# A change to a kernel

A Trainium2 kernel in raw Bass. Each change is traced through the code before it is run; then its result is given, and at the end why.

## The inputs

From the reference program:

~~~python
kernel_name = 'mk_seq_postln_d1_jaxref_r8_1f2560'
_drawn_inputs = setup_inputs
def setup_inputs(seed: int=0):
    np.random.seed(seed)
    _w = jnp.asarray
    def _L0_attn_setup():
        import jax, jax.numpy as jnp
        import numpy as np
        import math
        NUM_HEADS = 16
        key = jax.random.key(seed)
        ks = jax.random.split(key, 5)
        B, S, D = (2, 256, 256)
        scale = 1.0 / math.sqrt(D)
        return {'x': jax.random.normal(ks[0], (B, S, D), dtype=jnp.float32), 'Wq': jax.random.normal(ks[1], (D, D), dtype=jnp.float32) * scale, 'Wk': jax.random.normal(ks[2], (D, D), dtype=jnp.float32) * scale, 'Wv': jax.random.normal(ks[3], (D, D), dtype=jnp.float32) * scale, 'Wp': jax.random.normal(ks[4], (D, D), dtype=jnp.float32) * scale}
    _L0_attn_in = _L0_attn_setup()
    def _L0_ffn_setup():
        import jax, jax.numpy as jnp
        import numpy as np
        H, I, E, K = (256, 96, 8, 2)
        NUM_LOADED = 8
        key = jax.random.key(seed)
        ks = jax.random.split(key, 5)
        scale = 0.02
        return {'hidden_states': jax.random.normal(ks[0], (2, 128, H), dtype=jnp.float32), 'router_w': jax.random.normal(ks[1], (E, H), dtype=jnp.float32) * scale, 'gate_w': jax.random.normal(ks[2], (E, I, H), dtype=jnp.float32) * scale, 'up_w': jax.random.normal(ks[3], (E, I, H), dtype=jnp.float32) * scale, 'down_w': jax.random.normal(ks[4], (E, H, I), dtype=jnp.float32) * scale}
    _L0_ffn_in = _L0_ffn_setup()
    _d = {'L0_attn_x': _L0_attn_in['x'], 'L0_attn_Wq': _L0_attn_in['Wq'], 'L0_attn_Wk': _L0_attn_in['Wk'], 'L0_attn_Wv': _L0_attn_in['Wv'], 'L0_attn_Wp': _L0_attn_in['Wp'], 'L0_ffn_router_w': _L0_ffn_in['router_w'], 'L0_ffn_gate_w': _L0_ffn_in['gate_w'], 'L0_ffn_up_w': _L0_ffn_in['up_w'], 'L0_ffn_down_w': _L0_ffn_in['down_w']}
    _x0 = _d['L0_attn_x']
    _d['L0_attn_x'] = jax.random.normal(jax.random.fold_in(jax.random.key(seed), 1), (2, 512, 256), dtype=_x0.dtype)
    del _x0
    return _d
def setup_inputs(seed=0):
    import zlib
    import numpy as np
    out = dict(_drawn_inputs(seed))
    spreads = {}
    factors = {'L0_ffn_router_w': 8.0,
     'L0_ffn_gate_w': 7.777,
     'L0_ffn_up_w': 7.713,
     'L0_ffn_down_w': 7.692}
    for name, (base, spread) in spreads.items():
        noise = np.random.default_rng([zlib.crc32(name.encode()), seed]).standard_normal(out[name].shape)
        drawn = base * np.exp(spread * noise) if base else spread * noise
        out[name] = jnp.asarray(drawn.astype(out[name].dtype))
    for name, factor in factors.items():
        out[name] = (out[name] * factor).astype(out[name].dtype)
    return out
~~~

## The kernel

This version passes the check below. Parts that the changes do not touch are left out, as marked.

~~~python
from contextlib import ExitStack
import concourse.bass as bass
from concourse import mybir
F32 = mybir.dt.float32
F32R = mybir.dt.float32r
BF16 = mybir.dt.bfloat16
U32 = mybir.dt.uint32
ALU = mybir.AluOpType
ACT = mybir.ActivationFunctionType
AX = mybir.AxisListType
P = 128
B, S, D = 2, 512, 256
H, HD = 16, 16
KC = D // P
NT = S // P
QH = 4
NQ = H // QH
G = B * NQ
E, I = 8, 96
EI = E * I
FC = EI // P
EPS = 1e-5
SCALE = HD ** -0.5
MASKED = -1e30
STACK = 4 * HD
MAXROW = 96
SLOTS = 3
SEG = [0, 512, 896, 1152]
PTW = 1280
VW = 32
UNITS1 = [(3, [h]) for h in range(4)] + [(2, [h]) for h in range(4)] + [(1, [0, 1]), (1, [2, 3]), (0, [0, 1, 2, 3])]
UNITS2 = [(3 - t, hs) for t, hs in UNITS1]
NU = len(UNITS1)
CONSTS = 7 + 2 * SLOTS
CONSTS_ALL = CONSTS + E + 7
MASK_AFTER = [4, 8, 10, 11]
def make_plan():
    plan = [("PROJ", 0, n) for n in range(4)] + [("V", 0, n) for n in range(4)]
    first = [("S1", 0, u) for u in range(NU)] + [("NM", 0, 0)]
    rest = [("PROJ", 1, n) for n in range(4)] + [("V", 1, n) for n in range(4)]
    while rest or first:
        plan += first[:2]
        plan += rest[:1]
        first, rest = first[2:], rest[1:]
    for i in range(G + 1):
        extra = []
        if i == NQ + 1:
            extra = [("OTR", 0, 0), ("OTR", 0, 1), ("Y", 0, 0), ("Y", 0, 1), ("LN1", 0, 0), ("XT", 0, 0), ("XT", 0, 1),
                     ("RL", 0, 0), ("RT", 0, 0), ("RC", 0, 0)]
        for u in range(NU):
            if i + 1 < G:
                plan.append(("S1", i + 1, u))
            if i >= 1 and u in (0, 2, 4, 6):
                plan.append(("PV", i - 1, u // 2))
            if i < G and u % 2:
                plan.append(("S2", i, u // 2))
            if extra and u >= 1:
                plan.append(extra.pop(0))
        if i >= 1:
            plan.append(("OC", i - 1, 0))
        if i + 1 < G:
            plan.append(("NM", i + 1, 0))
        if i < G:
            for u in range(5, NU):
                plan.append(("S2", i, u))
                if u == 7 and i >= 1:
                    plan.append(("OT", i - 1, 0))
        else:
            plan.append(("OT", i - 1, 0))
    late = [("OTR", 1, 0), ("OTR", 1, 1), ("Y", 1, 0), ("Y", 1, 1), ("LN1", 1, 0), ("XT", 1, 0), ("XT", 1, 1),
            ("RL", 1, 0), ("RT", 1, 0), ("RC", 1, 0)]
    for b in range(B):
        for c in range(FC):
            plan.append(("GU", b, c))
            if b == 0:
                plan += late[:2]
                late = late[2:]
            if c >= 1:
                plan.append(("DN", b, c - 1))
        plan.append(("DN", b, FC - 1))
        plan.append(("LN2", b, 0))
    return plan
PLAN = make_plan()
MISC = {s: n for n, s in enumerate([s for s in PLAN if s[0] in ("OT", "OTR", "Y", "XT", "RL", "RT", "RC")])}
PROJ_BANK = {s: n for n, s in enumerate([s for s in PLAN if s[0] in ("PROJ", "V")])}
def layer_kernel(nc, xT_d, x_d, wqkv_d, wp_d, wr_d, wgu_d, wd_d, out_d):
    with ExitStack() as ctx:
        def sb(name, shape, dt=F32):
            return ctx.enter_context(nc.sbuf_tensor(name, shape, dt))
        def sem(name):
            return ctx.enter_context(nc.semaphore(name))
        early = sb("early", [P, 14 * 256])
        xT = early[:, 0:KC * B * S].rearrange("p (k n) -> p k n", k=KC)
        wqkv = early[:, KC * B * S:].rearrange("p (w k n) -> p w k n", w=3, k=KC)
        gu_raw = early[:, 0:KC * 2 * EI].rearrange("p (k n) -> p k n", k=KC)
        wp = sb("wp", [P, KC, D])
        wd_raw = sb("wd_raw", [P, FC, D])
        wr_raw = sb("wr_raw", [P, KC, E])
# ... lines 99 to 101 left out
        gu_hi = qk[0][:, 0:3].rearrange("p a k n -> p (a k n)").rearrange("p (k n) -> p k n", k=KC)
        gu_lo = qk[1][:, 0:3].rearrange("p a k n -> p (a k n)").rearrange("p (k n) -> p k n", k=KC)
        vv = sb("vv", [P, B * NT, H, VW])
        stacks = sb("stacks", [P, SLOTS, 2, QH, S], F32R)
        flat = [stacks[:, n].rearrange("p a h n -> p (a h n)") for n in range(SLOTS)]
        h_hl = flat[0][:, 0:3 * 2 * S].rearrange("p (r a n) -> p r a n", r=3, a=2)
        wd_hl = flat[2][:, 0:2 * FC * D].rearrange("p (a c n) -> p a c n", a=2, c=FC)
        pt = sb("pt", [P, 2, QH, PTW])
        temps = pt[:, 0].rearrange("p h n -> p (h n)")
        silu_g = temps[:, 0:2 * S].rearrange("p (r n) -> p r n", r=2)
        gated = temps[:, 2 * S:4 * S].rearrange("p (r n) -> p r n", r=2)
        hidden = temps[:, 4 * S:6 * S].rearrange("p (r n) -> p r n", r=2)
        ot = sb("ot", [P, 2, S])
# ... lines 115 to 138 left out
        identb = sb("identb", [P, P], BF16)
        maskb = sb("maskb", [P, P], BF16)
        spread = attnT[0:2 * E].rearrange("p k n -> p (k n)")[:, 0:EI]
        spread_r = sb("spread_r", [2 * E, EI], F32R)
        iota_e = sb("iota_e", [P, E])
        eps = sb("eps", [P, 1])
        bank = [ctx.enter_context(nc.psum_tensor(f"bank{n}", [P, 512], F32)) for n in range(8)]
        s1_bank, s2_bank, pv_bank, nm_bank, misc = bank[0:2], bank[2:4], bank[4:6], bank[6], bank[7]
        proj_bank = bank[2:6]
        up_bank, gate_bank, coef_bank, y_bank = bank[0:2], bank[2:4], bank[4], bank[5:7]
        ld_xT = [sem(f"ld_xT{b}") for b in range(B)]
        ld_wqkv, ld_wp, ld_x, ld_wr, ld_gu, ld_wd = (sem(n) for n in ("ld_wqkv", "ld_wp", "ld_x", "ld_wr", "ld_gu", "ld_wd"))
        consts = sem("consts")
        pool_own = sem("pool_own")
        proj = sem("proj")
        qk_hi = sem("qk_hi")
        qk_lo = sem("qk_lo")
        v_done = sem("v_done")
        filled = [sem(f"filled{n}") for n in range(SLOTS)]
        s1 = sem("s1")
        s1_read = sem("s1_read")
        nm_t = sem("nm_t")
        nm_hi = sem("nm_hi_done")
        nm_lo = sem("nm_lo_done")
        nm_in = sem("nm_in")
        s2 = sem("s2")
        exp_done = sem("exp_done")
        masked = sem("masked")
        pv = sem("pv")
        ot_copied = sem("ot_copied")
# ... lines 169 to 180 left out
        th_done = sem("th_done")
        coef_done = sem("coef_done")
        coefT_done = sem("coefT_done")
        gu_split = sem("gu_split")
        wd_split = sem("wd_split")
        gate = sem("gate")
        up = sem("up")
        silu_done = sem("silu_done")
        gated_done = sem("gated_done")
        hid = sem("hid")
        hid_hi = sem("hid_hi")
# ... lines 192 to 195 left out
        block = ctx.enter_context(nc.Block())
        @block.sync
        def _(sp):
            for b in range(B):
                sp.dma_start(xT[:, :, b * S:(b + 1) * S], xT_d[:, :, b * S:(b + 1) * S]).then_inc(ld_xT[b], 16)
                if b == 0:
                    sp.dma_start(wqkv, wqkv_d).then_inc(ld_wqkv, 16)
            sp.dma_start(x[:, :, :], x_d).then_inc(ld_x, 16)
            sp.dma_start(wp[:, :, :], wp_d).then_inc(ld_wp, 16)
            sp.dma_start(wr_raw[:, :, :], wr_d).then_inc(ld_wr, 16)
            sp.dma_start(wd_raw[:, :, :], wd_d).then_inc(ld_wd, 16)
            def fill(g):
                b, c, r = g // NQ, g % NQ // 2, 64 * (g % 2)
                sp.wait_ge(qk_lo, 4 * b + 2 * c + 2)
                sp.wait_ge(qk_hi, 4 * b + 2 * c + 2)
                if g >= SLOTS:
                    sp.wait_ge(s2, NU * (g - SLOTS + 1))
                for side, parts in ((0, (0, 1, 0, 1)), (1, (2, 2, 3, 3))):
                    for n, part in enumerate(parts):
                        sp.dma_start(stacks[HD * n:HD * n + HD, g % SLOTS, side, :, :].bitcast(F32),
                                     qk[b][r:r + 64, part, c, :].bitcast(F32)).then_inc(filled[g % SLOTS], 16)
            for step, g, u in PLAN:
                if step == "S1" and u == 0 and g == 0:
                    fill(0)
                if step == "V" and g == 1 and u == 0:
                    fill(1)
                    fill(2)
                if step == "NM":
                    sp.wait_ge(nm_hi, g + 1)
                    sp.wait_ge(nm_lo, g + 1)
                    for n in range(2):
                        sp.dma_start(stacks[MAXROW + n:MAXROW + n + 1, g % SLOTS, 1, :, :].bitcast(F32),
                                     nm[n][:, :].bitcast(F32)).then_inc(nm_in, 16)
                    if g == 0:
                        sp.wait_ge(proj, len(PROJ_BANK))
                        sp.dma_start(gu_raw, wgu_d).then_inc(ld_gu, 16)
                    if g >= 1 and g + 2 < G:
                        fill(g + 2)
                if step == "LN2":
                    sp.wait_ge(ln_done, 2 + g + 1)
                    sp.dma_start(out_d[:, g * NT:(g + 1) * NT, :], x[:, g * NT:(g + 1) * NT, :]).then_inc(stored, 16)
            sp.wait_ge(stored, 16 * B)
        @block.gpsimd
        def _(pool):
            made = 0
            def make(ins):
                nonlocal made
                made += 1
                ins.then_inc(consts, 1)
                pool.wait_ge(consts, made)
# ... lines 246 to 266 left out
            make(nc.gpsimd.tensor_copy(spread_r[:, :], spread[:, :]))
            pool.wait_ge(ld_wr, 16)
            make(nc.gpsimd.tensor_copy(wr[:, :, 0:E], wr_raw[:, :, :]))
            make(nc.gpsimd.tensor_tensor(wr[:, :, E:2 * E], wr_raw[:, :, :], wr[:, :, 0:E].bitcast(F32), ALU.subtract))
            assert made == CONSTS_ALL
            own = 0
            def split(hi, lo, raw, done):
                nonlocal own
                nc.gpsimd.tensor_copy(hi, raw).then_inc(pool_own, 1)
                own += 1
                pool.wait_ge(pool_own, own)
                nc.gpsimd.tensor_tensor(lo, raw, hi.bitcast(F32), ALU.subtract).then_inc(done, 1)
            for step, g, u in PLAN:
                if step == "S2" and u + 1 in MASK_AFTER:
                    j = MASK_AFTER.index(u + 1)
                    pool.wait_ge(exp_done, NU * g + u + 1)
                    v = pt[:, g % 2, :, SEG[j]:SEG[j] + P]
                    nc.gpsimd.affine_select(out=v, in_=v, compare_op=ALU.is_ge, fill=0.0, base=0,
                                            pattern=[[0, QH], [1, P]], channel_multiplier=-1).then_inc(masked, 1)
                    if g == 6 and j == 0:
                        pool.wait_ge(ld_gu, 16)
                        for n in range(SLOTS):
                            pool.wait_ge(filled[n], 128 * ((G - 1 - n) // SLOTS + 1))
                    if (g == 6 and j < 3) or (g == 7 and j < 3):
                        n = 3 * (g - 6) + j
                        for k in range(KC):
                            cols = slice(n * 256, n * 256 + 256)
                            split(gu_hi[:, k, cols], gu_lo[:, k, cols], gu_raw[:, k, cols], gu_split)
                    if g in (6, 7) and j == 3:
                        if g == 6:
                            pool.wait_ge(ld_wd, 16)
                        for c in range(3 * (g - 6), 3 * (g - 6) + 3):
                            split(wd_hl[:, 0, c, :], wd_hl[:, 1, c, :], wd_raw[:, c, :], wd_split)
                if step == "GU":
                    n = FC * g + u
                    pool.wait_ge(hid_hi, n + 1)
                    if n >= 3:
                        pool.wait_ge(down, n - 2)
                    nc.gpsimd.tensor_tensor(h_hl[:, n % 3, 1, :], hidden[:, n % 2, :], h_hl[:, n % 3, 0, :].bitcast(F32),
                                            ALU.subtract).then_inc(hid_lo, 1)
        @block.scalar
        def _(act):
            for step, g, u in PLAN:
                if step == "PROJ":
                    act.wait_ge(proj, PROJ_BANK[step, g, u] + 1)
                    nc.scalar.copy(qk[g][:, 2 * (u % 2), u // 2, :], proj_bank[PROJ_BANK[step, g, u] % 4][:, :]).then_inc(qk_hi, 1)
                elif step == "V":
                    act.wait_ge(proj, PROJ_BANK[step, g, u] + 1)
                    nc.scalar.copy(vv[:, g * NT + u, :, 0:HD],
                                   proj_bank[PROJ_BANK[step, g, u] % 4][:, 0:D].rearrange("p (h d) -> p h d", h=H)).then_inc(v_done, 1)
                elif step == "NM":
                    act.wait_ge(nm_t, g + 1)
                    if g >= 1:
                        act.wait_ge(nm_in, 32 * g)
                    nc.scalar.mul(nm[0][:, :], nm_bank[0:QH, :], -1.0).then_inc(nm_hi, 1)
                elif step == "S2":
                    j, heads = UNITS2[u]
                    w = S - P * j
                    n = NU * g + u
                    act.wait_ge(s2, n + 1)
                    if g >= 2 and u == 0:
                        act.wait_ge(pv, NT * (g - 1))
                    nc.scalar.activation(pt[:, g % 2, heads[0]:heads[-1] + 1, SEG[j]:SEG[j] + w],
                                         s2_bank[n % 2][:, 0:w * len(heads)].rearrange("p (h n) -> p h n", h=len(heads)),
                                         ACT.Exp, scale=SCALE).then_inc(exp_done, 1)
                elif step == "OC":
                    act.wait_ge(pv, NT * (g + 1))
                    if g >= 2:
                        act.wait_ge(m_full, MISC["OT", g - 2, 0] + 1)
                    nc.scalar.copy(ot[:, g % 2, :], pv_bank[g % 2][:, :]).then_inc(ot_copied, 1)
                elif step == "OTR":
                    act.wait_ge(m_full, MISC[step, g, u] + 1)
                    if g == 0 and u == 0:
                        act.wait_ge(consts, CONSTS_ALL)
                    nc.scalar.copy(attnT[:, u, :], misc[:, :]).then_inc(m_read, 1)
                elif step == "LN1":
                    act.wait_ge(stat_done, NT * (g + 1))
                    act.wait_ge(consts, CONSTS_ALL)
                    nc.scalar.activation(std[:, NT * g:NT * g + NT], mv[:, NT * g:NT * g + NT, 1], ACT.Sqrt,
                                         bias=eps[:, :]).then_inc(std_done, 1)
# ... lines 347 to 356 left out
                elif step == "RT":
                    act.wait_ge(gap_done, g + 1)
                    nc.scalar.activation(th[:, :], gap[:, :], ACT.Tanh, scale=0.5).then_inc(th_done, 1)
                elif step == "GU":
                    n = FC * g + u
                    act.wait_ge(gate, n + 1)
                    if n == 0:
                        act.wait_ge(pv, NT * G)
                    if n >= 2:
                        act.wait_ge(gated_done, n - 1)
                    nc.scalar.activation(silu_g[:, n % 2, :], gate_bank[n % 2][:, :], ACT.Silu).then_inc(silu_done, 1)
                    act.wait_ge(hid, n + 1)
                    if n >= 3:
                        act.wait_ge(down, n - 2)
                    nc.scalar.copy(h_hl[:, n % 3, 0, :], hidden[:, n % 2, :]).then_inc(hid_hi, 1)
        @block.vector
        def _(dve):
            own = 0
            def then(ins):
                nonlocal own
                own += 1
                ins.then_inc(dve_own, 1)
                dve.wait_ge(dve_own, own)
            def norm_stats(n):
                then(nc.vector.bn_stats(stats[:, n, :], x[:, n % (B * NT), :]))
                nc.vector.bn_aggr(mv[:, n, :], stats[:, n, :]).then_inc(stat_done, 1)
            def norm_apply(first, count):
                dve.wait_ge(std_done, first // NT + 1)
                then(nc.vector.reciprocal(rstd[:, first:first + NT], std[:, first:first + NT]))
                for n in range(first, first + NT):
                    t = n % (B * NT)
                    last = nc.vector.tensor_scalar(x[:, t, :], x[:, t, :], mv[:, n, 0:1], rstd[:, n:n + 1],
                                                   ALU.subtract, ALU.mult)
                last.then_inc(ln_done, 1)
            for step, g, u in PLAN:
                if step == "PROJ":
                    n = PROJ_BANK[step, g, u]
                    side = 2 * (u % 2)
                    dve.wait_ge(qk_hi, 4 * g + u + 1)
                    nc.vector.tensor_tensor(qk[g][:, side + 1, u // 2, :], proj_bank[n % 4][:, :],
                                            qk[g][:, side, u // 2, :].bitcast(F32), ALU.subtract).then_inc(qk_lo, 1)
                elif step == "S1":
                    t, heads = UNITS1[u]
                    w = P * (t + 1)
                    n = NU * g + u
                    dve.wait_ge(s1, n + 1)
                    nc.vector.tensor_reduce(mx[:, g % 2, t, heads[0]:heads[-1] + 1],
                                            s1_bank[n % 2][:, 0:w * len(heads)].rearrange("p (h n) -> p h n", h=len(heads)),
                                            AX.X, ALU.max).then_inc(s1_read, 1)
                elif step == "NM":
                    dve.wait_ge(nm_hi, g + 1)
                    nc.vector.scalar_tensor_tensor(out=nm[1][:, :], in0=nm_bank[0:QH, :], scalar=-1.0,
                                                   in1=nm[0][:, :].bitcast(F32), op0=ALU.mult,
                                                   op1=ALU.subtract).then_inc(nm_lo, 1)
                elif step == "OT":
                    m = misc[:, :].rearrange("p (t h c) -> p t h c", t=NT, h=QH)
                    dve.wait_ge(m_full, MISC[step, g, u] + 1)
                    if g == NQ:
                        dve.wait_ge(m_full, MISC["OTR", 0, 1] + 1)
# ... lines 416 to 483 left out
                elif step == "RC":
                    dve.wait_ge(m_full, MISC[step, g, u] + 1)
                    nc.vector.tensor_copy(coefT[:, g, :], misc[0:2 * E, :]).then_inc(coefT_done, 1)
                    dve.wait_ge(coefT_done, g + 1)
                    dve.sem_inc(m_read, 1)
                elif step == "GU":
                    n = FC * g + u
                    dve.wait_ge(silu_done, n + 1)
                    dve.wait_ge(up, n + 1)
                    nc.vector.tensor_tensor(gated[:, n % 2, :], up_bank[n % 2][:, :], silu_g[:, n % 2, :],
                                            ALU.mult).then_inc(gated_done, 1)
                    dve.wait_ge(gated_done, n + 1)
                    if n >= 2:
                        dve.wait_ge(hid_lo, n - 1)
                    nc.vector.tensor_tensor(hidden[:, n % 2, :], coef_bank[:, :], gated[:, n % 2, :],
                                            ALU.mult).then_inc(hid, 1)
        @block.tensor
        def _(pe):
            def misc_free(step):
                if MISC[step] >= 1:
                    pe.wait_ge(m_read, MISC[step])
            for step, g, u in PLAN:
                if step in ("PROJ", "V"):
                    n = PROJ_BANK[step, g, u]
                    if n == 0:
                        pe.wait_ge(ld_wqkv, 16)
                    if n == 0 or step == "PROJ" and g == 1 and u == 0:
                        pe.wait_ge(ld_xT[g], 16)
                    before = [s for s, m in PROJ_BANK.items() if m == n - 4]
                    if before and before[0][0] == "PROJ":
                        pe.wait_ge(qk_lo, 4 * before[0][1] + before[0][2] + 1)
                    elif before:
                        pe.wait_ge(v_done, 4 * before[0][1] + before[0][2] + 1)
                    for k in range(KC):
                        if step == "PROJ":
# ... lines 519 to 525 left out
                elif step == "S1":
# ... lines 527 to 529 left out
                    if u == 0:
                        pe.wait_ge(filled[g % SLOTS], 128 * (g // SLOTS + 1))
                    if n == 0:
                        pe.wait_ge(consts, CONSTS)
                    if n >= 2:
                        pe.wait_ge(s1_read, n - 1)
                    for m, h in enumerate(heads):
                        nc.tensor.matmul(s1_bank[n % 2][:, m * w:m * w + w], stacks[0:MAXROW, g % SLOTS, 1, h, t * P:t * P + P],
                                         stacks[0:MAXROW, g % SLOTS, 0, h, 0:w], start=True, stop=False)
                        last = nc.tensor.matmul(s1_bank[n % 2][:, m * w + w - P:m * w + w], identb[:, :], maskb[:, :],
                                                start=False, stop=True)
                    last.then_inc(s1, 1)
                elif step == "NM":
                    pe.wait_ge(s1_read, NU * (g + 1))
                    if g >= 1:
                        pe.wait_ge(nm_lo, g)
                    for t in range(NT):
                        last = nc.tensor.transpose(nm_bank[0:QH, t * P:t * P + P], mx[:, g % 2, t, :], ident[:, :])
                    last.then_inc(nm_t, 1)
                elif step == "S2":
                    j, heads = UNITS2[u]
                    w = S - P * j
                    n = NU * g + u
                    if u == 0:
                        pe.wait_ge(nm_in, 32 * (g + 1))
                    if n == 0:
                        pe.wait_ge(qk_lo, 8)
                        pe.wait_ge(v_done, 8)
                    if n >= 2:
                        pe.wait_ge(exp_done, n - 1)
                    for m, h in enumerate(heads):
                        last = nc.tensor.matmul(s2_bank[n % 2][:, m * w:m * w + w],
# ... lines 562 to 564 left out
                elif step == "PV":
                    j = u
                    pe.wait_ge(masked, NT * g + j + 1)
                    if g >= 2 and j == 0:
                        pe.wait_ge(ot_copied, g - 1)
                    for h in range(QH):
                        last = nc.tensor.matmul(pv_bank[g % 2][32 * h:32 * h + VW, j * P:S],
                                                vv[:, g // NQ * NT + j, g % NQ * QH + h, :],
                                                pt[:, g % 2, h, SEG[j]:SEG[j] + S - P * j],
                                                start=(j == 0), stop=(j == NT - 1))
                    last.then_inc(pv, 1)
                elif step == "OT":
                    misc_free((step, g, u))
                    pe.wait_ge(ot_copied, g + 1)
                    for t in range(NT):
                        last = nc.tensor.transpose(misc[:, t * P:t * P + P], ot[:, g % 2, t * P:t * P + P], ident[:, :])
# ... lines 581 to 623 left out
                elif step == "GU":
                    n = FC * g + u
                    if n == 0:
                        pe.wait_ge(gu_split, KC * 6)
                        pe.wait_ge(exp_done, NU * G)
                        pe.wait_ge(s1_read, NU * G)
                        pe.wait_ge(ot_copied, G)
                        pe.wait_ge(nm_lo, G)
                    if u == 0:
                        pe.wait_ge(x1T_done, KC * (g + 1))
                    if n >= 2:
                        pe.wait_ge(silu_done, n - 1)
                        pe.wait_ge(gated_done, n - 1)
                    for dst, col in ((gate_bank[n % 2], u * P), (up_bank[n % 2], EI + u * P)):
                        for k in range(KC):
                            for w, part in ((gu_lo, 0), (gu_hi, 1), (gu_hi, 0)):
                                last = nc.tensor.matmul(dst[:, :], w[:, k, col:col + P], x1T[:, part, g, k, :],
                                                        start=(k == 0 and w is gu_lo), stop=(k == KC - 1 and w is gu_hi and part == 0))
                        if dst is gate_bank[n % 2]:
                            last.then_inc(gate, 1)
                    if u == 0:
                        pe.wait_ge(coefT_done, g + 1)
                    if n >= 1:
                        pe.wait_ge(hid, n)
                    nc.tensor.matmul(coef_bank[:, :], spread_r[:, u * P:u * P + P], coefT[:, g, :],
                                     start=True, stop=True).then_inc(up, 1)
                elif step == "DN":
                    n = FC * g + u
                    pe.wait_ge(hid_hi, n + 1)
                    pe.wait_ge(hid_lo, n + 1)
                    if n == 0:
                        pe.wait_ge(wd_split, FC)
                    if u == 0 and g >= 1:
                        pe.wait_ge(y_read, 2 * g)
                    for t in range(NT):
                        for part, w in ((1, 0), (0, 1), (0, 0)):
# ... lines 660 to 664 left out
def kernel(L0_attn_x, L0_attn_Wq, L0_attn_Wk, L0_attn_Wv, L0_attn_Wp, L0_ffn_router_w, L0_ffn_gate_w, L0_ffn_up_w, L0_ffn_down_w):
# ... lines 666 to 668 left out
    def rows(a):
        return np.ascontiguousarray(a.reshape(-1, P, a.shape[1]).transpose(1, 0, 2))
    def by_group(w):
        return w.T.reshape(D, NQ, QH, HD).transpose(0, 1, 3, 2).reshape(D, D)
    x = np.asarray(L0_attn_x).reshape(B * S, D)
    wq, wk, wv, wp = (np.asarray(w) for w in (L0_attn_Wq, L0_attn_Wk, L0_attn_Wv, L0_attn_Wp))
    gate, up, down = (np.asarray(w) for w in (L0_ffn_gate_w, L0_ffn_up_w, L0_ffn_down_w))
# ... lines 676 to 683 left out
    aps = [nc.dram_tensor(n + "_dram", a.shape, mybir.dt.from_np(a.dtype), kind="ExternalInput").ap() for n, a in arrays.items()]
    out = nc.dram_tensor("out_dram", [P, B * NT, D], F32, kind="ExternalOutput").ap()
# ... lines 686 to 689 left out
~~~

## The check

Each version is built for the chip and then run in the instruction-level simulator with its race detector on. The run must end, and the outputs must be finite and agree with the reference within bounds. A version can fail by a data race, a semaphore race, a deadlock, NaN or inf, wrong values, a read of memory that it has not written, or a refusal by the build. The simulator fills memory that was never written with NaN and refuses most reads of bytes that still belong to an earlier tile.

## Change 1, to the kernel above

~~~diff
--- before.py
+++ after.py
@@ -34,51 +34,52 @@
 CONSTS = 7 + 2 * SLOTS
 CONSTS_ALL = CONSTS + E + 7
 MASK_AFTER = [4, 8, 10, 11]
+LEAD = NU + 5
+def chain(b):
+    return [("OTR", b, 0), ("OTR", b, 1), ("Y", b, 0), ("Y", b, 1), ("LN1", b, 0), ("XT", b, 0), ("XT", b, 1),
+            ("RL", b, 0), ("RT", b, 0), ("RC", b, 0)]
 def make_plan():
     plan = [("PROJ", 0, n) for n in range(4)] + [("V", 0, n) for n in range(4)]
-    first = [("S1", 0, u) for u in range(NU)] + [("NM", 0, 0)]
-    rest = [("PROJ", 1, n) for n in range(4)] + [("V", 1, n) for n in range(4)]
-    while rest or first:
-        plan += first[:2]
-        plan += rest[:1]
-        first, rest = first[2:], rest[1:]
-    for i in range(G + 1):
-        extra = []
-        if i == NQ + 1:
-            extra = [("OTR", 0, 0), ("OTR", 0, 1), ("Y", 0, 0), ("Y", 0, 1), ("LN1", 0, 0), ("XT", 0, 0), ("XT", 0, 1),
-                     ("RL", 0, 0), ("RT", 0, 0), ("RC", 0, 0)]
-        for u in range(NU):
-            if i + 1 < G:
-                plan.append(("S1", i + 1, u))
-            if i >= 1 and u in (0, 2, 4, 6):
-                plan.append(("PV", i - 1, u // 2))
-            if i < G and u % 2:
-                plan.append(("S2", i, u // 2))
-            if extra and u >= 1:
-                plan.append(extra.pop(0))
-        if i >= 1:
-            plan.append(("OC", i - 1, 0))
-        if i + 1 < G:
-            plan.append(("NM", i + 1, 0))
-        if i < G:
-            for u in range(5, NU):
-                plan.append(("S2", i, u))
-                if u == 7 and i >= 1:
-                    plan.append(("OT", i - 1, 0))
-        else:
-            plan.append(("OT", i - 1, 0))
-    late = [("OTR", 1, 0), ("OTR", 1, 1), ("Y", 1, 0), ("Y", 1, 1), ("LN1", 1, 0), ("XT", 1, 0), ("XT", 1, 1),
-            ("RL", 1, 0), ("RT", 1, 0), ("RC", 1, 0)]
-    for b in range(B):
-        for c in range(FC):
-            plan.append(("GU", b, c))
-            if b == 0:
-                plan += late[:2]
-                late = late[2:]
-            if c >= 1:
-                plan.append(("DN", b, c - 1))
-        plan.append(("DN", b, FC - 1))
-        plan.append(("LN2", b, 0))
+    second = [("PROJ", 1, n) for n in range(4)] + [("V", 1, n) for n in range(4)]
+    links = []
+    for s in range(G * NU + LEAD):
+        if s < G * NU:
+            plan.append(("S1", s // NU, s % NU))
+        if s % 2 and second:
+            plan.append(second.pop(0))
+        if s >= NU and s % NU == 0 and s <= G * NU:
+            plan.append(("NM", s // NU - 1, 0))
+        if s >= LEAD:
+            g, u = divmod(s - LEAD, NU)
+            plan.append(("S2", g, u))
+            if g >= 1 and u in (2, 4, 6, 8):
+                plan.append(("PV", g - 1, u // 2 - 1))
+            if g >= 1 and u == 9:
+                plan.append(("OC", g - 1, 0))
+            if g >= 1 and u == 10:
+                plan.append(("OT", g - 1, 0))
+                if g == NQ:
+                    links = chain(0)
+            if links and u % 2 and u < 10:
+                plan.append(links.pop(0))
+            if g in (1, 2, 3) and u in (1, 3, 5, 7):
+                plan.append(("GH", 0, 4 * (g - 1) + u // 2))
+    plan += links
+    links = chain(1)
+    plan += [("PV", G - 1, j) for j in range(NT)] + [("OC", G - 1, 0), ("GU", 0, 0), ("OT", G - 1, 0)]
+    n_links = {1: 2, 2: 3, 3: 0, 4: 3, 5: 1, 6: 0, 7: 1}
+    for n in range(1, B * FC + 3):
+        if n < B * FC:
+            plan.append(("GU", n // FC, n % FC))
+        for _ in range(n_links.get(n, 0)):
+            plan.append(links.pop(0))
+        if n - 1 < B * FC:
+            plan.append(("CB", (n - 1) // FC, (n - 1) % FC))
+        if 0 <= n - 2 < B * FC:
+            plan.append(("DN", (n - 2) // FC, (n - 2) % FC))
+            if (n - 2) % FC == FC - 1:
+                plan.append(("LN2", (n - 2) // FC, 0))
+    assert not links
     return plan
 PLAN = make_plan()
 MISC = {s: n for n, s in enumerate([s for s in PLAN if s[0] in ("OT", "OTR", "Y", "XT", "RL", "RT", "RC")])}
@@ -143,11 +144,16 @@
         iota_e = sb("iota_e", [P, E])
         eps = sb("eps", [P, 1])
         bank = [ctx.enter_context(nc.psum_tensor(f"bank{n}", [P, 512], F32)) for n in range(8)]
-        s1_bank, s2_bank, pv_bank, nm_bank, misc = bank[0:2], bank[2:4], bank[4:6], bank[6], bank[7]
-        proj_bank = bank[2:6]
-        up_bank, gate_bank, coef_bank, y_bank = bank[0:2], bank[2:4], bank[4], bank[5:7]
+        s1_bank, s2_bank, pv_bank, nm_bank, misc = bank[0:3], bank[3:5], bank[5], bank[6], bank[7]
+        proj_bank = bank[3:7]
+        ffn_bank, coef_bank, y_bank = bank[0:3], bank[6], bank[3:5]
+        def gate_bank(n):
+            return ffn_bank[2 * n % 3]
+        def up_bank(n):
+            return ffn_bank[(2 * n + 1) % 3]
         ld_xT = [sem(f"ld_xT{b}") for b in range(B)]
-        ld_wqkv, ld_wp, ld_x, ld_wr, ld_gu, ld_wd = (sem(n) for n in ("ld_wqkv", "ld_wp", "ld_x", "ld_wr", "ld_gu", "ld_wd"))
+        ld_wp, ld_x, ld_wr, ld_gu, ld_wd = (sem(n) for n in ("ld_wp", "ld_x", "ld_wr", "ld_gu", "ld_wd"))
+        ld_w = [sem(f"ld_w{n}") for n in "qkv"]
         consts = sem("consts")
         pool_own = sem("pool_own")
         proj = sem("proj")
@@ -181,10 +187,12 @@
         th_done = sem("th_done")
         coef_done = sem("coef_done")
         coefT_done = sem("coefT_done")
+        gu_hi_done = sem("gu_hi_done")
         gu_split = sem("gu_split")
         wd_split = sem("wd_split")
         gate = sem("gate")
         up = sem("up")
+        coefs = sem("coefs")
         silu_done = sem("silu_done")
         gated_done = sem("gated_done")
         hid = sem("hid")
@@ -196,14 +204,9 @@
         block = ctx.enter_context(nc.Block())
         @block.sync
         def _(sp):
-            for b in range(B):
-                sp.dma_start(xT[:, :, b * S:(b + 1) * S], xT_d[:, :, b * S:(b + 1) * S]).then_inc(ld_xT[b], 16)
-                if b == 0:
-                    sp.dma_start(wqkv, wqkv_d).then_inc(ld_wqkv, 16)
-            sp.dma_start(x[:, :, :], x_d).then_inc(ld_x, 16)
-            sp.dma_start(wp[:, :, :], wp_d).then_inc(ld_wp, 16)
-            sp.dma_start(wr_raw[:, :, :], wr_d).then_inc(ld_wr, 16)
-            sp.dma_start(wd_raw[:, :, :], wd_d).then_inc(ld_wd, 16)
+            sp.dma_start(xT[:, :, 0:S], xT_d[:, :, 0:S]).then_inc(ld_xT[0], 16)
+            sp.dma_start(wqkv[:, 0], wqkv_d[:, 0]).then_inc(ld_w[0], 16)
+            sp.dma_start(wqkv[:, 2], wqkv_d[:, 2]).then_inc(ld_w[2], 16)
             def fill(g):
                 b, c, r = g // NQ, g % NQ // 2, 64 * (g % 2)
                 sp.wait_ge(qk_lo, 4 * b + 2 * c + 2)
@@ -214,12 +217,15 @@
                     for n, part in enumerate(parts):
                         sp.dma_start(stacks[HD * n:HD * n + HD, g % SLOTS, side, :, :].bitcast(F32),
                                      qk[b][r:r + 64, part, c, :].bitcast(F32)).then_inc(filled[g % SLOTS], 16)
+            fill(0)
+            sp.dma_start(xT[:, :, S:2 * S], xT_d[:, :, S:2 * S]).then_inc(ld_xT[1], 16)
+            fill(1)
+            fill(2)
+            sp.dma_start(x[:, :, :], x_d).then_inc(ld_x, 16)
+            sp.dma_start(wp[:, :, :], wp_d).then_inc(ld_wp, 16)
+            sp.dma_start(wr_raw[:, :, :], wr_d).then_inc(ld_wr, 16)
+            sp.dma_start(wd_raw[:, :, :], wd_d).then_inc(ld_wd, 16)
             for step, g, u in PLAN:
-                if step == "S1" and u == 0 and g == 0:
-                    fill(0)
-                if step == "V" and g == 1 and u == 0:
-                    fill(1)
-                    fill(2)
                 if step == "NM":
                     sp.wait_ge(nm_hi, g + 1)
                     sp.wait_ge(nm_lo, g + 1)
@@ -229,8 +235,8 @@
                     if g == 0:
                         sp.wait_ge(proj, len(PROJ_BANK))
                         sp.dma_start(gu_raw, wgu_d).then_inc(ld_gu, 16)
-                    if g >= 1 and g + 2 < G:
-                        fill(g + 2)
+                if step == "S2" and u == NU - 1 and g + SLOTS < G:
+                    fill(g + SLOTS)
                 if step == "LN2":
                     sp.wait_ge(ln_done, 2 + g + 1)
                     sp.dma_start(out_d[:, g * NT:(g + 1) * NT, :], x[:, g * NT:(g + 1) * NT, :]).then_inc(stored, 16)
@@ -270,12 +276,7 @@
             make(nc.gpsimd.tensor_tensor(wr[:, :, E:2 * E], wr_raw[:, :, :], wr[:, :, 0:E].bitcast(F32), ALU.subtract))
             assert made == CONSTS_ALL
             own = 0
-            def split(hi, lo, raw, done):
-                nonlocal own
-                nc.gpsimd.tensor_copy(hi, raw).then_inc(pool_own, 1)
-                own += 1
-                pool.wait_ge(pool_own, own)
-                nc.gpsimd.tensor_tensor(lo, raw, hi.bitcast(F32), ALU.subtract).then_inc(done, 1)
+            pieces = [(k, slice(n * 256, n * 256 + 256)) for k in range(KC) for n in range(6)]
             for step, g, u in PLAN:
                 if step == "S2" and u + 1 in MASK_AFTER:
                     j = MASK_AFTER.index(u + 1)
@@ -283,21 +284,25 @@
                     v = pt[:, g % 2, :, SEG[j]:SEG[j] + P]
                     nc.gpsimd.affine_select(out=v, in_=v, compare_op=ALU.is_ge, fill=0.0, base=0,
                                             pattern=[[0, QH], [1, P]], channel_multiplier=-1).then_inc(masked, 1)
-                    if g == 6 and j == 0:
-                        pool.wait_ge(ld_gu, 16)
+                    if g == 5 and j == 0:
                         for n in range(SLOTS):
                             pool.wait_ge(filled[n], 128 * ((G - 1 - n) // SLOTS + 1))
-                    if (g == 6 and j < 3) or (g == 7 and j < 3):
-                        n = 3 * (g - 6) + j
-                        for k in range(KC):
-                            cols = slice(n * 256, n * 256 + 256)
-                            split(gu_hi[:, k, cols], gu_lo[:, k, cols], gu_raw[:, k, cols], gu_split)
-                    if g in (6, 7) and j == 3:
-                        if g == 6:
+                    if g >= 5:
+                        for k, cols in pieces[4 * (g - 5) + j:4 * (g - 5) + j + 1]:
+                            n = 4 * (g - 5) + j
+                            pool.wait_ge(gu_hi_done, n + 1)
+                            nc.gpsimd.tensor_tensor(gu_lo[:, k, cols], gu_raw[:, k, cols], gu_hi[:, k, cols].bitcast(F32),
+                                                    ALU.subtract).then_inc(gu_split, 1)
+                    if g >= 6 and j >= 1:
+                        c = 3 * (g - 6) + j - 1
+                        if c == 0:
                             pool.wait_ge(ld_wd, 16)
-                        for c in range(3 * (g - 6), 3 * (g - 6) + 3):
-                            split(wd_hl[:, 0, c, :], wd_hl[:, 1, c, :], wd_raw[:, c, :], wd_split)
-                if step == "GU":
+                        nc.gpsimd.tensor_copy(wd_hl[:, 0, c, :], wd_raw[:, c, :]).then_inc(pool_own, 1)
+                        own += 1
+                        pool.wait_ge(pool_own, own)
+                        nc.gpsimd.tensor_tensor(wd_hl[:, 1, c, :], wd_raw[:, c, :], wd_hl[:, 0, c, :].bitcast(F32),
+                                                ALU.subtract).then_inc(wd_split, 1)
+                if step == "CB":
                     n = FC * g + u
                     pool.wait_ge(hid_hi, n + 1)
                     if n >= 3:
@@ -306,6 +311,7 @@
                                             ALU.subtract).then_inc(hid_lo, 1)
         @block.scalar
         def _(act):
+            act.dma_start(wqkv[:, 1], wqkv_d[:, 1]).then_inc(ld_w[1], 16)
             for step, g, u in PLAN:
                 if step == "PROJ":
                     act.wait_ge(proj, PROJ_BANK[step, g, u] + 1)
@@ -314,6 +320,14 @@
                     act.wait_ge(proj, PROJ_BANK[step, g, u] + 1)
                     nc.scalar.copy(vv[:, g * NT + u, :, 0:HD],
                                    proj_bank[PROJ_BANK[step, g, u] % 4][:, 0:D].rearrange("p (h d) -> p h d", h=H)).then_inc(v_done, 1)
+                elif step == "GH":
+                    if u == 0:
+                        act.wait_ge(ld_gu, 16)
+                        act.wait_ge(filled[0], 256)
+                        act.wait_ge(filled[1], 128)
+                        act.wait_ge(filled[2], 128)
+                    k, cols = u // 6, slice(u % 6 * 256, u % 6 * 256 + 256)
+                    nc.scalar.copy(gu_hi[:, k, cols], gu_raw[:, k, cols]).then_inc(gu_hi_done, 1)
                 elif step == "NM":
                     act.wait_ge(nm_t, g + 1)
                     if g >= 1:
@@ -333,7 +347,7 @@
                     act.wait_ge(pv, NT * (g + 1))
                     if g >= 2:
                         act.wait_ge(m_full, MISC["OT", g - 2, 0] + 1)
-                    nc.scalar.copy(ot[:, g % 2, :], pv_bank[g % 2][:, :]).then_inc(ot_copied, 1)
+                    nc.scalar.copy(ot[:, g % 2, :], pv_bank[:, :]).then_inc(ot_copied, 1)
                 elif step == "OTR":
                     act.wait_ge(m_full, MISC[step, g, u] + 1)
                     if g == 0 and u == 0:
@@ -364,7 +378,11 @@
                         act.wait_ge(pv, NT * G)
                     if n >= 2:
                         act.wait_ge(gated_done, n - 1)
-                    nc.scalar.activation(silu_g[:, n % 2, :], gate_bank[n % 2][:, :], ACT.Silu).then_inc(silu_done, 1)
+                    nc.scalar.activation(silu_g[:, n % 2, :], gate_bank(n)[:, :], ACT.Silu).then_inc(silu_done, 1)
+                    if n == B * FC - 1:
+                        nc.scalar.preload_act_table(ACT.Sqrt)
+                elif step == "CB":
+                    n = FC * g + u
                     act.wait_ge(hid, n + 1)
                     if n >= 3:
                         act.wait_ge(down, n - 2)
@@ -401,7 +419,7 @@
                     n = NU * g + u
                     dve.wait_ge(s1, n + 1)
                     nc.vector.tensor_reduce(mx[:, g % 2, t, heads[0]:heads[-1] + 1],
-                                            s1_bank[n % 2][:, 0:w * len(heads)].rearrange("p (h n) -> p h n", h=len(heads)),
+                                            s1_bank[n % 3][:, 0:w * len(heads)].rearrange("p (h n) -> p h n", h=len(heads)),
                                             AX.X, ALU.max).then_inc(s1_read, 1)
                 elif step == "NM":
                     dve.wait_ge(nm_hi, g + 1)
@@ -489,9 +507,14 @@
                 elif step == "GU":
                     n = FC * g + u
                     dve.wait_ge(silu_done, n + 1)
+                    if n >= 2:
+                        dve.wait_ge(hid, n - 1)
                     dve.wait_ge(up, n + 1)
-                    nc.vector.tensor_tensor(gated[:, n % 2, :], up_bank[n % 2][:, :], silu_g[:, n % 2, :],
+                    nc.vector.tensor_tensor(gated[:, n % 2, :], up_bank(n)[:, :], silu_g[:, n % 2, :],
                                             ALU.mult).then_inc(gated_done, 1)
+                elif step == "CB":
+                    n = FC * g + u
+                    dve.wait_ge(coefs, n + 1)
                     dve.wait_ge(gated_done, n + 1)
                     if n >= 2:
                         dve.wait_ge(hid_lo, n - 1)
@@ -505,8 +528,8 @@
             for step, g, u in PLAN:
                 if step in ("PROJ", "V"):
                     n = PROJ_BANK[step, g, u]
-                    if n == 0:
-                        pe.wait_ge(ld_wqkv, 16)
+                    if g == 0 and (step == "PROJ" and u < 2 or step == "V" and u == 0):
+                        pe.wait_ge(ld_w[1 - u % 2 if step == "PROJ" else 2], 16)
                     if n == 0 or step == "PROJ" and g == 1 and u == 0:
                         pe.wait_ge(ld_xT[g], 16)
                     before = [s for s, m in PROJ_BANK.items() if m == n - 4]
@@ -531,17 +554,20 @@
                         pe.wait_ge(filled[g % SLOTS], 128 * (g // SLOTS + 1))
                     if n == 0:
                         pe.wait_ge(consts, CONSTS)
-                    if n >= 2:
-                        pe.wait_ge(s1_read, n - 1)
+                    if n >= 3:
+                        pe.wait_ge(s1_read, n - 2)
                     for m, h in enumerate(heads):
-                        nc.tensor.matmul(s1_bank[n % 2][:, m * w:m * w + w], stacks[0:MAXROW, g % SLOTS, 1, h, t * P:t * P + P],
+                        nc.tensor.matmul(s1_bank[n % 3][:, m * w:m * w + w], stacks[0:MAXROW, g % SLOTS, 1, h, t * P:t * P + P],
                                          stacks[0:MAXROW, g % SLOTS, 0, h, 0:w], start=True, stop=False)
-                        last = nc.tensor.matmul(s1_bank[n % 2][:, m * w + w - P:m * w + w], identb[:, :], maskb[:, :],
+                        last = nc.tensor.matmul(s1_bank[n % 3][:, m * w + w - P:m * w + w], identb[:, :], maskb[:, :],
                                                 start=False, stop=True)
                     last.then_inc(s1, 1)
                 elif step == "NM":
                     pe.wait_ge(s1_read, NU * (g + 1))
-                    if g >= 1:
+                    if g == 0:
+                        pe.wait_ge(qk_lo, 8)
+                        pe.wait_ge(v_done, 8)
+                    else:
                         pe.wait_ge(nm_lo, g)
                     for t in range(NT):
                         last = nc.tensor.transpose(nm_bank[0:QH, t * P:t * P + P], mx[:, g % 2, t, :], ident[:, :])
@@ -552,9 +578,6 @@
                     n = NU * g + u
                     if u == 0:
                         pe.wait_ge(nm_in, 32 * (g + 1))
-                    if n == 0:
-                        pe.wait_ge(qk_lo, 8)
-                        pe.wait_ge(v_done, 8)
                     if n >= 2:
                         pe.wait_ge(exp_done, n - 1)
                     for m, h in enumerate(heads):
@@ -565,10 +588,10 @@
                 elif step == "PV":
                     j = u
                     pe.wait_ge(masked, NT * g + j + 1)
-                    if g >= 2 and j == 0:
-                        pe.wait_ge(ot_copied, g - 1)
+                    if g >= 1 and j == 0:
+                        pe.wait_ge(ot_copied, g)
                     for h in range(QH):
-                        last = nc.tensor.matmul(pv_bank[g % 2][32 * h:32 * h + VW, j * P:S],
+                        last = nc.tensor.matmul(pv_bank[32 * h:32 * h + VW, j * P:S],
                                                 vv[:, g // NQ * NT + j, g % NQ * QH + h, :],
                                                 pt[:, g % 2, h, SEG[j]:SEG[j] + S - P * j],
                                                 start=(j == 0), stop=(j == NT - 1))
@@ -625,34 +648,36 @@
                     n = FC * g + u
                     if n == 0:
                         pe.wait_ge(gu_split, KC * 6)
-                        pe.wait_ge(exp_done, NU * G)
                         pe.wait_ge(s1_read, NU * G)
-                        pe.wait_ge(ot_copied, G)
-                        pe.wait_ge(nm_lo, G)
                     if u == 0:
                         pe.wait_ge(x1T_done, KC * (g + 1))
-                    if n >= 2:
-                        pe.wait_ge(silu_done, n - 1)
-                        pe.wait_ge(gated_done, n - 1)
-                    for dst, col in ((gate_bank[n % 2], u * P), (up_bank[n % 2], EI + u * P)):
+                    for dst, col, done in ((gate_bank(n), u * P, gate), (up_bank(n), EI + u * P, up)):
+                        if done is gate and n >= 2:
+                            pe.wait_ge(gated_done, n - 1)
+                        if done is up and n >= 1:
+                            pe.wait_ge(silu_done, n)
                         for k in range(KC):
                             for w, part in ((gu_lo, 0), (gu_hi, 1), (gu_hi, 0)):
                                 last = nc.tensor.matmul(dst[:, :], w[:, k, col:col + P], x1T[:, part, g, k, :],
                                                         start=(k == 0 and w is gu_lo), stop=(k == KC - 1 and w is gu_hi and part == 0))
-                        if dst is gate_bank[n % 2]:
-                            last.then_inc(gate, 1)
+                        last.then_inc(done, 1)
+                elif step == "CB":
+                    n = FC * g + u
+                    if n == 0:
+                        pe.wait_ge(nm_lo, G)
                     if u == 0:
                         pe.wait_ge(coefT_done, g + 1)
                     if n >= 1:
                         pe.wait_ge(hid, n)
                     nc.tensor.matmul(coef_bank[:, :], spread_r[:, u * P:u * P + P], coefT[:, g, :],
-                                     start=True, stop=True).then_inc(up, 1)
+                                     start=True, stop=True).then_inc(coefs, 1)
                 elif step == "DN":
                     n = FC * g + u
                     pe.wait_ge(hid_hi, n + 1)
                     pe.wait_ge(hid_lo, n + 1)
                     if n == 0:
                         pe.wait_ge(wd_split, FC)
+                        pe.wait_ge(exp_done, NU * G)
                     if u == 0 and g >= 1:
                         pe.wait_ge(y_read, 2 * g)
                     for t in range(NT):
~~~

### Trace

1. The hunks in the diff's order.
- `make_plan`: a new flat loop over `s`, with `LEAD = NU + 5`, new steps `GH` and `CB`, and new places for `NM`, `V`, `S2` and `PV`.
- Banks: `s1_bank` is 0-2, `s2_bank` 3-4, `pv_bank` 5, `nm_bank` 6, `misc` 7, `proj_bank` 3-6, `ffn_bank` 0-2, `coef_bank` 6, `y_bank` 3-4. `ld_wqkv` is replaced by three `ld_w`.
- Semaphores `gu_hi_done` and `coefs` are new.
- sync: weight loads are split, and fills 0 to 2 move ahead of the plan loop. Later fills move to the last `S2` of a group.
- gpsimd: gu split low halves and wd split are rescheduled, and the `hid_lo` work moves to `CB`.
- scalar: it gets a DMA for `wqkv[:, 1]`, a `GH` step, `gate_bank(n)`, a table preload, and `CB`.
- vector: `s1_bank[n % 3]`, a `hid` wait, and `CB`.
- tensor: `ld_w` waits, S1 over three banks, the `qk_lo`/`v_done` waits moved from `S2` to `NM`, one PV bank, the GU waits, `CB`, and the `exp_done` wait moved to `DN`.

2. The plan by hand. `UNITS1` has 4 + 4 + 2 + 1 = 11 entries, so `NU` = 11 and `LEAD` = 16. The prefix is PROJ(0,0..3), V(0,0..3). `second` holds PROJ(1,0..3), then V(1,0..3), and one item is popped at each odd `s`:
- s = 1, 3, 5, 7 give PROJ(1,0..3).
- s = 9 gives V(1,0), s = 11 V(1,1), s = 13 V(1,2), s = 15 V(1,3).

`("NM", s // NU - 1, 0)` first appears at s = 11. At s = 11 the order is S1(1,0), V(1,1), NM(0). S2(0,0) comes at s = 16. So V(1,2) and V(1,3) follow NM(0), and all eight V steps precede S2(0,0).

3. The plan's tail. `chain(0)` is assigned at g = 4, u = 10, and is popped at u = 1, 3, 5, 7, 9 of g = 5 and g = 6, ten pops in all. `n_links` sums to 2 + 3 + 0 + 3 + 1 + 0 + 1 = 10, so `assert not links` holds. Python construction raises nothing here.

4. Early loads and fills. `fill(0)` and `fill(1)` wait `qk_lo` and `qk_hi` at 2, and `fill(2)` waits 4. PROJ(0,0..3) raise both to 4, needing only `ld_xT[0]` and `ld_w`. Does the queue block the second half of xT? It sits after `fill(0)`, which needs PROJ(0,0..1) only, so it is issued. The PE wait list is `ld_w[1]` at PROJ(0,0), `ld_w[0]` at PROJ(0,1), and `ld_w[2]` at V(0,0). Side 0 is the moving operand of S1, filled from parts 0 and 1, which u even writes. That fits the k weights being index 1. The projection matmuls are left out, so that pairing is not fully visible.

5. Banks in the prefix. PROJ and V number n = 0..15 over banks 3-6, each guarded by `qk_lo` or `v_done` of step n - 4. S1 uses banks 0-2 with `s1_read` at n - 2 for n >= 3, which is unit n - 3's reader. The two sets are disjoint, so no conflict arises here.

6. The NM hunk. NM uses bank 6, which is also `proj_bank[3]`, hence the moved guard:
`if g == 0: pe.wait_ge(qk_lo, 8)` and `pe.wait_ge(v_done, 8)`.
Can `v_done` be 8 at that point? The increment is on scalar: `nc.scalar.copy(vv[:, g * NT + u, :, 0:HD], ...).then_inc(v_done, 1)`, one per V step, after `act.wait_ge(proj, PROJ_BANK[step, g, u] + 1)`. The V steps that PE has issued before NM(0) are V(0,0..3), V(1,0) and V(1,1), which makes six. V(1,2) is number 14 among the PROJ/V steps, so its copy needs `proj` at 15, and that comes from a PE matmul placed after NM(0) in the PE stream.

7. Is there another source? `v_done` has no other increment in the printed scalar, vector, sync or gpsimd code. The left-out PE lines 519 to 525 are the body of the projection matmuls, and `proj` is their counter. The kernel before the change put this wait at S2 n == 0, after all of `rest`, with a total of exactly 8, so a hidden extra increment would have made that guard loose. Nothing printed suggests one. The companion waits are fine: `s1_read` at 11 is met by S1(0,0..10) at s = 0..10, and `qk_lo` at 8 by PROJ(1,3) at s = 7.

8. Does another engine release PE? Scalar follows the same plan: after V(1,1) it reaches NM and waits `nm_t` at 1, which PE's NM transposes would post. Vector finishes S1(1,0), then waits `nm_hi` at 1. Sync finishes its fills and loads, then waits `nm_hi` and `nm_lo` at 1. GpSimd waits `exp_done`. All four stand behind PE, and PE stands on `v_done` at 6 of 8. Each engine runs its own stream in order, and PE's permitted reordering covers LDWEIGHTS only, as the TensorE page of the Trainium skill states, so V(1,2)'s matmul cannot pass the wait.

9. Remaining places, briefly. Fill g + 3 sits at S2(g,10), at s = 11g + 26, ahead of S1(g+3,0) at s = 11g + 33. Its wait `s2 >= 11(g+1)` is met by that S2, so it opens no cycle. With one PV bank, `ot_copied >= g` before PV(g,0) is met by OC(g-1), which the plan places first. GU bank use: gate(n) = 2n % 3 and up(n) = (2n+1) % 3. Gate(2) = bank 1 was up(0), covered by `gated_done` at 1. Up(1) = bank 0 was gate(0), covered by `silu_done` at 1. The scalar `preload_act_table` call is not described by the skill, and nothing printed shows it refused.

10. Weighing. The cycle of steps 6 to 8 is fixed by the plan order and holds on every schedule: PE waits for `v_done` 8 at NM(0), while two of the eight increments depend on PE work placed later. It falls early in the run, before GH, PV or any FFN step, and the accesses before it are ordered. The forecast is a deadlock.

Verdict before the run: it deadlocks (chance of passing: 2 in 100).

### Result

The version deadlocked.

~~~text
DeadlockException: Deadlock detected!
simulate(): machine quiescent with 73 timeline(s) still parked — deadlock:
  core 0 I-1441: parked on SemWait { wait: SyncWait { sync_type: semaphore, id: 115, ant_name: Some("v_done"), wait_mode: sem_ge_imm, wait_value: Some(8), wait_reg: None }, receive_overhead_ns: 29 }
  core 0 I-252: parked on SemWait { wait: SyncWait { sync_type: semaphore, id: 126, ant_name: Some("exp_done"), wait_mode: sem_ge_imm, wait_value: Some(4), wait_reg: None }, receive_overhead_
~~~

## Trying a fix

Step 6 found this fault. The message's core 0 I-1441 is the tensor engine's `pe.wait_ge(v_done, 8)` at NM(0), where six V copies are reachable; I-252, on `exp_done` 4, is gpsimd waiting behind it. The message is cut there. V(1,2) and V(1,3) must precede NM(0).

~~~diff
--- before.py
+++ after.py
@@ -46,5 +46,5 @@
         if s < G * NU:
             plan.append(("S1", s // NU, s % NU))
-        if s % 2 and second:
+        if s and second:
             plan.append(second.pop(0))
         if s >= NU and s % NU == 0 and s <= G * NU:
~~~

The eight items now fall at s = 1 to 8, so V(1,3) precedes NM(0) at s = 11 in every stream and `v_done` can reach 8. The full wait must stay, because V(1,3) is number 15 and writes bank 6, which NM uses. Each guard of step n - 4 still points backward. The remaining risk is a later fault, in GH or the feed-forward part, or in left-out lines such as the weight pairing; the printed counts and bank guards there hold. Chance of passing: 83 in 100.

The patched version passed the check.

The run confirms that eight `v_done` increments before NM(0) release the tensor engine, and the check met no second fault behind the deadlock; the patched version was not run on a chip. The patch cures the fault and leaves the guard on bank 6 whole. It gives up the every-other-slot spacing: the second batch's PROJ and V steps now follow S1(0,1) to S1(0,8), one after each, instead of reaching out to slot 15.

## Why change 1 failed

Program order in the code decides: a wait can count only increments that need no work queued behind it on its own engine.

In the kernel before the change the same wait stood in `S2` at `n == 0`, after all of `rest`. NM itself needed no such guard there, because `proj_bank = bank[2:6]` left bank 6 out.

A chip would hang too (not run): the TensorE page lets only LDWEIGHTS be pulled ahead, while matmuls stay in program order.

The trace in hindsight. The forecast was right, and by the true cause: steps 6 and 8 decided it, and both hold.

Step 4 left the weight pairing partly to the omitted projection lines, and step 7 judged the unseen lines 519 to 525 by inference. The patched version's pass agrees with both. Step 9 left `preload_act_table` open; the patched version keeps it, so the build and the simulator accept it. The fill, PV and GU orders of step 9 also stand in the patched version. The trace named no second fault, and the run showed none.

To carry over. When a wait is moved to an earlier step, or the interleaving of the steps around it is rewritten, list the slot of every producer step up to the wait, and check that the awaited count is reachable without work queued behind the wait on the same engine.
